# Conditional token mixing followed by a top-two mixture-of-experts layer with residual

A Trainium2 kernel in raw Bass, and a series of changes to it. Each change is traced through the code, then its result is given.

The kernel works on tiles of 128 tokens; its tables are laid out for `NTILE` = 32 tiles in `NG` = 8 groups of four, with `KD` = 8 weight chunks and 8 experts. In the first loop TensorE runs `product` for each tile, VectorE turns the result with `turn_tokens`, and `gate`, `unstack`, `choose`, `ranks`, `slots` and `fill` pick two experts per token and list the tokens of each expert. Seven early tiles of expert 0 follow, then the scheduled tiles: rows are gathered from `y_dram`, turned, split into a high and a low part on ScalarE and VectorE, multiplied by split expert weights, given bias and ReLU, and added into `out` by indirect DMAs. The base value of each `out` row is the token itself, brought by DRAM copies and by stores of the last token tiles from SBUF. Every order between engines is a counted semaphore, and the vector engine orders its own dependent steps through `own`.

## The inputs

The reference program's inputs, by name, type and shape:

~~~text
x: float32 [64, 64, 1024]
itok_B_0_15: int32 [64]
L0_cond_weights: float32 [16, 64, 64]
L0_ffn_W_gate: float32 [1024, 8]
L0_ffn_b_gate: float32 [8]
L0_ffn_W_e: float32 [8, 1024, 1024]
L0_ffn_b_e: float32 [8, 1024]
~~~

## The kernel

This version passes the check below. Parts that the changes do not touch are left out, as marked.

~~~python
from contextlib import ExitStack
import numpy as np
import concourse.bass as bass
from concourse import mybir
from concourse.alu_op_type import AluOpType as ALU
P = 128
F32, F32R, BF16 = mybir.dt.float32, mybir.dt.float32r, mybir.dt.bfloat16
I32, U32, F16 = mybir.dt.int32, mybir.dt.uint32, mybir.dt.float16
ACTF = mybir.ActivationFunctionType
AX = mybir.AxisListType
BANK = 512
class Chain:
    def __init__(self, eng, sem):
        self.eng, self.sem, self.n = eng, sem, 0
    def __call__(self, ins):
        self.n += 1
        ins.then_inc(self.sem, 1)
        self.eng.wait_ge(self.sem, self.n)
def build(nc, x, itok, cond_w, gate_w, gate_b, exp_w, exp_b, out, y_dram, table):
    B, C, D = x.shape
    NCOND = cond_w.shape[0]
    E, _, H = exp_w.shape
    TOK = B * C
    PAIR = P // C
    KD = D // P
    NH = H // BANK
    NTILE = TOK // P
    G = 4
    NG = NTILE // G
    EARLY = 7
    FIRST = 3
    TPE = TOK // P
    NT = 2 * TOK // P + E - 1 + EARLY
    NL = NT + 7
    COLS = E * TPE
    Q = 4
    R = P // Q
    DQ = D // Q
    NB = D // R
    WARM = 40
    LAND = 16 * E
    RUN = G * P
    W = P // 2
    KR = RUN // W
    RAW = 4
    HALF = RAW * H
    SURE = 2 * TOK // P
    OS = 4
# ... lines 49 to 54 left out
    with ExitStack() as ctx:
        def sb(name, shape, dt=F32):
            return ctx.enter_context(nc.sbuf_tensor(name, shape, dt))
        def pb(name, shape, dt=F32):
            return ctx.enter_context(nc.psum_tensor(name, shape, dt))
        def sem(name):
            return ctx.enter_context(nc.semaphore(name))
        with ExitStack() as lent:
            def lend(name, shape, dt=F32):
                return lent.enter_context(nc.sbuf_tensor(name, shape, dt))
# ... lines 65 to 67 left out
        with ExitStack() as lent:
# ... lines 69 to 71 left out
            LT = lend("LT", [P, P])
# ... lines 73 to 120 left out
        before = raw[:, 2, G * P + P:G * P + P + P // 2].bitcast(BF16)
        ones = raw[:, 2, G * P + P + P // 2:G * P + 2 * P].bitcast(BF16)
        spare = bias[:, 0:COLS]
        count_i = bias[:, COLS:COLS + P].bitcast(I32)
        zero = bias[0:1, H:2 * H]
        chunk = [raw[:, 0, :], raw[:, 1, :], bias[:, 0:H], bias[:, H:2 * H]]
        fetched = [raw[:, 0, :], raw[:, 1, :]]
        early_t = bias[:, H:2 * H]
        taken = [G * P + 2 * P]
        def small(n):
            at = taken[0]
            taken[0] += n
            assert taken[0] <= H
            return raw[:, 2, at:at + n]
        rev = small(E)
        rev_i = small(E).bitcast(I32)
        top = small(Q)
# ... lines 138 to 151 left out
        words = idx_all[:, :, :].rearrange("p a c -> p (a c)").bitcast(F32)
        used = [0]
        def word(n, parts=P):
            at = used[0]
            used[0] += n
            return words[0:parts, at:at + n]
        L2 = word(Q * E).rearrange("p (g e) -> p g e", g=Q)
        eq = word(Q * E).rearrange("p (g e) -> p g e", g=Q)
        oh = word(2 * Q * E).rearrange("p (r g e) -> p r g e", r=2, g=Q)
        picked = word(2 * Q * E).rearrange("p (r g e) -> p r g e", r=2, g=Q)
        ge_at = words[0:1, used[0]:used[0] + NL * (E - 1)]
        cond = word(B, parts=1).bitcast(I32)
        ge = ge_at.rearrange("p (t e) -> p t e", t=NL)
        assert used[0] - B + NL * (E - 1) <= COLS * Q
# ... lines 166 to 172 left out
        psG = pb("psG", [P, BANK])
        psR = pb("psR", [P, BANK])
        ranks_at, sums_at = slice(0, Q * E), slice(2 * Q * E, 3 * Q * E)
        psX = pb("psX", [P, BANK])
        psL = pb("psL", [P, BANK])
        total_at, from_at = slice(Q * E, Q * E + E), slice(0, Q)
        s_xin = [sem(f"s_xin{i}") for i in range(2 * G)]
        s_xout = [sem(f"s_xout{i}") for i in range(G)]
        s_yout = [sem(f"s_yout{i}") for i in range(G)]
        s_raw0 = [sem(f"s_raw0{i}") for i in range(RAW)]
        s_raw = [sem(f"s_raw{i}") for i in range(RAW)]
        s_copy = [sem(f"s_copy{i}") for i in range(2)]
        s_sc = [sem(f"s_sc{i}") for i in range(NG)]
        s_first = [sem(f"s_first{i}") for i in range(EARLY)]
        s_yx = [sem(f"s_yx{i}") for i in range(2)]
        s_from = sem("s_from")
        s_run, s_fill2, s_list = sem("s_run"), sem("s_fill2"), sem("s_list")
# ... lines 190 to 193 left out
        s_wg, s_g, s_LT, s_u = sem("s_wg"), sem("s_g"), sem("s_LT"), sem("s_u")
        s_mask, s_rank, s_rr, s_sched = sem("s_mask"), sem("s_rank"), sem("s_rr"), sem("s_sched")
        s_hi, s_split, s_bias = sem("s_hi"), sem("s_split"), sem("s_bias")
        s_to, s_pad, s_same = sem("s_to"), sem("s_pad"), sem("s_same")
        s_zt, s_ahi, s_alo, s_mm = sem("s_zt"), sem("s_ahi"), sem("s_alo"), sem("s_mm")
        s_bo, s_out, s_add = sem("s_bo"), sem("s_out"), sem("s_add")
        s_tab, s_idx, s_ixg, s_ixs, s_sp, s_step = (
            sem("s_tab"), sem("s_idx"), sem("s_ixg"), sem("s_ixs"), sem("s_sp"), sem("s_step"))
        STORES = range(NTILE - G, NTILE)
        left = range(0, NTILE - G, 2)
        SPLITS = {5: 0, 7: 1, 10: 2, 13: 3, 16: 4, 19: 5, 23: 6, 26: 7}
        GATE = {G * g + 5: g for g in range(NG - 1)}
        GATE2 = {G * g + 6: g for g in range(NG - 1)}
        UNSTACK = {G * g + 7: g for g in range(NG - 1)}
        RANKS = {G * g + 9: g for g in range(NG - 2)}
        FILL = {G * g + 11: g for g in range(NG - 2)}
        LIST = {G * g + 12: g for g in range(NG - 3)}
        READS = {G * t + 15: t for t in range(G)}
        FROM = {G * t + 19: t for t in range(G)}
        HIGH = G * G * P
        X = 2 * G
        def x_at(s):
            return rows[:, s, :] if s < G else more_x[:, s - G, :]
        def tile(i, c):
            return i * 4 + c, i * 2 + c // 2, c % 4
        def turns(t):
            n, half, m = t
            return half - (2 if m % 2 else 3)
        def out_of(t):
            n, half, m = t
            return o_first[:, n, :] if isinstance(n, int) and n < FIRST else o_sb[m]
        def guard(eng):
            n = eng.value_load(tiles_n[0:1, 0:1], min_val=SURE, max_val=NT)
            def there(t, do):
                with eng.If(n > t):
                    do()
            return there
        def always(t, do):
            do()
        with nc.Block() as block:
            @block.sync
            def _(sp):
                def load(n):
                    sp.dma_start(x_at(n % X), x_rows[n * P:(n + 1) * P, :]).then_inc(s_xin[n % X], 16)
                def store(n):
                    sp.wait_ge(s_xin[n % X], n // X * 16 + 16)
                    sp.dma_start(out[n * P:(n + 1) * P, :], x_at(n % X)).then_inc(s_xout[n % G], 16)
                def read_first(t):
                    sp.wait_ge(s_sc[t], LAND)
                    for q in range(Q):
                        sp.dma_start(first[q * R:(q + 1) * R, t, :], slots_by[:, t, :]).then_inc(s_first[t], 16)
                at = [sp.alloc_register(f"start{e}") for e in range(E)]
                def table_out(g):
# ... lines 247 to 256 left out
                def load_bias(e):
                    sp.dma_start(bias[:, bass.ds((e % 2) * H, H)],
                                 exp_b[bass.ds(e, 1), :].rearrange("o h -> (o h)").partition_broadcast(P)
                                 ).then_inc(s_bias, 16)
                def load_chunk(e, k):
                    sp.dma_start(raw[:, k % RAW, :], w_rows[bass.ds(e * D + k * P, P), :]).then_inc(s_raw[k % RAW], 16)
                def copy(c):
                    if c >= 2:
                        sp.wait_ge(s_copy[c % 2], c // 2 * 16)
                    at = slice(left[c] * P, (left[c] + 2) * P)
                    sp.dma_start(out[at, :].rearrange("(o r) d -> r o d", o=2),
                                 x_rows[at, :].rearrange("(o r) d -> r o d", o=2)).then_inc(s_copy[c % 2], 16)
                sp.dma_start(cond, itok).then_inc(s_cond, 16)
                for n in range(X):
# ... lines 271 to 273 left out
                for n in range(NTILE):
                    if n in STORES:
                        store(n)
                    elif n + X < NTILE:
                        sp.wait_ge(s_y, n + 1)
                        load(n + X)
                    if n in LIST:
                        table_out(LIST[n])
                    if n in READS:
                        read_first(READS[n])
                sp.wait_ge(s_y, NTILE - 2)
                copy(0)
                copy(1)
# ... lines 287 to 299 left out
                for c in range(6, len(left)):
                    copy(c)
                sp.wait_ge(s_alo, EARLY)
                sp.wait_ge(s_bias, 16)
                load_bias(1)
                sp.wait_ge(s_zt, EARLY)
                sp.wait_ge(s_sched, 1)
                sp.wait_ge(s_bd, NTILE * PAIR)
                for k in range(KD):
                    if k >= RAW:
                        sp.wait_ge(s_split, KD + k - RAW + 1)
                    load_chunk(1, k)
                with sp.Fori(2, E, 1) as e:
                    for k in range(KD):
                        sp.wait_ge(s_split, e * KD + (k - RAW + 1))
                        sp.sem_inc(s_sp, 1)
                        load_chunk(e, k)
# ... lines 317 to 323 left out
            def _(pool):
# ... lines 325 to 341 left out
                pool.dma_start(y_dram[0:1, :], zero).then_inc(s_spare, 16)
                pool.dma_start(zeros_at, spare.bitcast(U32)).then_inc(s_fill, 16)
                for q in range(Q):
                    pool.dma_start(wgc[:, q * KD:(q + 1) * KD, :],
                                   gate_w.rearrange("(k q i) e -> q i k e", k=KD, q=Q)[q]).then_inc(s_gw, 16)
                def load_first(k):
                    if k < RAW:
                        pool.wait_ge(s_y, 2 * k + 1)
                    if k == 2:
                        pool.wait_ge(s_fill, 16)
                        pool.wait_ge(s_const, 3)
                    if k == 3:
                        pool.wait_ge(s_spare, 16)
                    if k >= RAW:
                        pool.wait_ge(s_split, k - RAW + 1)
                    pool.dma_start(chunk[k % RAW], w_rows[k * P:(k + 1) * P, :]).then_inc(s_raw0[k % RAW], 16)
                def early(t):
                    if t < 2:
                        pool.wait_ge(s_split, RAW + t + 1)
                    else:
                        pool.wait_ge(s_zt, t - 1)
                    for s in range(G):
                        pool.wait_ge(s_yout[s], 16 * (t + 1))
                    pool.wait_ge(s_from, t + 1)
                    for a in range(Q):
                        pool.indirect_dma_start(
                            out=fetched[t % 2][:, a * DQ:(a + 1) * DQ], out_offset=None,
                            in_=y_parts[0:(1 + (t + 1) * G * P) * Q, :],
                            in_offset=bass.IndirectOffsetOnAxis(ap=from_q[:, t, a:a + 1], axis=0)
                            ).then_inc(s_yx[t % 2], 16)
                def gather(t):
                    n, half, m = t
                    slot = m % 2
                    c = pool.value_load(tile_c[0:1, bass.ds(n, 1)], min_val=0, max_val=COLS - 1)
                    nc.gpsimd.tensor_copy(idx_g[:, slot, :].unsqueeze(2), idx_all[:, :, bass.ds(c, 1)]).then_inc(s_ixg, 1)
                    pool.wait_ge(s_ixg, n - (EARLY - 1))
                    pool.sem_inc(s_step, 1)
                    for a in range(Q):
                        pool.indirect_dma_start(
                            out=rows[:, slot, a * DQ:(a + 1) * DQ], out_offset=None, in_=y_parts[0:(1 + TOK) * Q, :],
                            in_offset=bass.IndirectOffsetOnAxis(ap=idx_g[:, slot, a:a + 1], axis=0)
                            ).then_inc(s_yg[slot], 16)
                def regather(t):
                    pool.wait_ge(s_zt, t[0] - 1)
                    gather(t)
                def scatter_early(t):
                    for j in range(2):
                        pool.wait_ge(s_copy[j], (t + 1) * 16)
                    if t:
                        pool.wait_ge(s_add, t * 16)
                    pool.wait_ge(s_out, t + 1)
                    pool.wait_ge(s_to, t + 1)
                    pool.indirect_dma_start(
                        out=out, out_offset=bass.IndirectOffsetOnAxis(ap=first_to[:, t:t + 1], axis=0),
                        in_=out_of(tile(0, t)), in_offset=None, compute_op=ALU.add).then_inc(s_add, 16)
                def scatter(t):
                    n, half, m = t
                    pool.wait_ge(s_add, n * 16)
                    c = pool.value_load(tile_c[0:1, bass.ds(n, 1)], min_val=0, max_val=COLS - 1)
                    nc.gpsimd.tensor_copy(idx_s[:, m:m + 1], idx_row[:, bass.ds(c, 1)]).then_inc(s_ixs, 1)
                    pool.wait_ge(s_ixs, n - (EARLY - 1))
                    pool.wait_ge(s_out, n + 1)
                    pool.sem_inc(s_step, 1)
                    pool.indirect_dma_start(
                        out=out, out_offset=bass.IndirectOffsetOnAxis(ap=idx_s[:, m:m + 1], axis=0),
                        in_=o_sb[m], in_offset=None, compute_op=ALU.add).then_inc(s_add, 16)
                for k in range(RAW):
                    load_first(k)
                load_first(4)
                load_first(5)
                load_first(6)
                load_first(7)
                early(0)
                early(1)
                early(2)
                early(3)
                early(4)
                pool.wait_ge(s_pad, 16)
                scatter_early(0)
                early(5)
                scatter_early(1)
                early(6)
                scatter_early(2)
                pool.wait_ge(s_y, NTILE - G)
                pool.wait_ge(s_idx, 1)
                gather(tile(0, EARLY))
# ... lines 428 to 447 left out
            def _(pe):
                def product(n, j):
# ... lines 450 to 453 left out
                    for h in range(D // BANK):
                        last = nc.tensor.matmul(psO[j % 2][:, h * BANK:(h + 1) * BANK], bd[:, j % G, :],
                                                x_at(j)[:, h * BANK:(h + 1) * BANK], start=True, stop=True)
                    last.then_inc(s_y, 1)
                def gate(g, odd, half):
                    if half == 0:
                        if not (isinstance(g, int) and g == 0):
                            pe.wait_ge(s_LT, g)
                        pe.wait_ge(s_turn, g * G + G)
                    for b in range(half * (NB // 2), (half + 1) * (NB // 2)):
                        j = b % Q
                        last = nc.tensor.matmul(psG[j * R:(j + 1) * R, 0:P], wgb[:, b, :], turned[:, odd, b, :],
                                                start=(b < Q), stop=(b >= NB - Q), skip_group_check=True,
                                                tile_position=(0, j * R))
                    if half:
                        last.then_inc(s_g, 1)
                def fill(g):
                    pe.wait_ge(s_run, g + 1)
                    if g:
                        pe.wait_ge(s_list, g)
                    for c in range(2 * Q):
                        last = nc.tensor.matmul(psL[0:E * KR, 0:W], run_hot[:, c, :, :].rearrange("p e k -> p (e k)"),
                                                place_hot[:, c, :], start=(c == 0), stop=(c == 2 * Q - 1))
                    last.then_inc(s_fill2, 1)
                def unstack(g):
# ... lines 479 to 481 left out
                    nc.tensor.matmul(psR[:, sums_at], LT[:, :], stack[:, :], start=True, stop=False)
                    nc.tensor.matmul(psR[:, sums_at], ones_f[0:1, :], gb, start=False, stop=True).then_inc(s_u, 1)
                def ranks(g):
                    pe.wait_ge(s_mask, g + 1)
                    for a in range(Q - 1):
                        nc.tensor.matmul(psR[:, (a + 1) * E:Q * E].rearrange("p (a e) -> p a e", e=E), ones,
                                         mask[:, a:a + 1, :].to_broadcast([P, Q - 1 - a, E]), start=(a == 0),
                                         stop=False, skip_group_check=True)
                    nc.tensor.matmul(psR[:, ranks_at], before, mask[:, :, :].rearrange("p a e -> p (a e)"),
                                     start=False, stop=True, skip_group_check=True)
                    for a in range(Q):
                        last = nc.tensor.matmul(psR[:, total_at], ones, mask[:, a, :], start=(a == 0), stop=(a == Q - 1))
                    last.then_inc(s_rank, 1)
                def products(t, ps, e, slot, ks=range(KD), hooks={}):
                    n, half, m = t
                    p = m % 2
# ... lines 498 to 512 left out
                def early_products(t, ks=range(KD), hooks={}):
                    if ks[0] == 0:
                        pe.wait_ge(s_alo, t + 1)
                        pe.wait_ge(s_split, RAW)
                        if t >= 2:
                            pe.wait_ge(s_bo, t - 1)
                        else:
                            pe.wait_ge(s_yc, NTILE - 1 + t)
                    products(tile(0, t), psO[t % 2], 0, 0, ks, hooks)
                def all_products(t):
# ... lines 523 to 525 left out
                    pe.wait_ge(s_alo, n + 1)
                    pe.wait_ge(s_split, e * KD + RAW)
                    pe.wait_ge(s_bo, n - 1)
                    products(t, psO[m % 2], e, slot)
# ... lines 530 to 532 left out
                for n in range(NTILE):
                    product(n, n % X)
                    if n == G - 1:
                        pe.wait_ge(s_gw, 16 * Q)
                        pe.wait_ge(s_same, 1)
                        nc.tensor.matmul(psX[:, 0:NB * E], spread[0:R, :], wgc[:, :, :].rearrange("p b e -> p (b e)"),
                                         start=True, stop=True).then_inc(s_gr, 1)
                    if n == G + 1:
                        pe.wait_ge(s_wg, 1)
# ... lines 542 to 544 left out
                    if n in UNSTACK:
                        unstack(UNSTACK[n])
                    if n in RANKS:
                        ranks(RANKS[n])
                    if n in GATE:
                        gate(GATE[n], GATE[n] % 2, 0)
                    if n in FILL:
                        fill(FILL[n])
                early_products(0, hooks={3: lambda: ranks(NG - 2), 4: lambda: gate(NG - 1, 1, 0),
                                         5: lambda: gate(NG - 1, 1, 1), 7: lambda: unstack(NG - 1)})
                early_products(1, hooks={0: lambda: fill(NG - 2), 2: lambda: ranks(NG - 1), 7: lambda: fill(NG - 1)})
                early_products(2)
                early_products(3)
# ... lines 558 to 570 left out
            def _(act):
# ... lines 572 to 576 left out
                def conditions(g):
                    act.load(regs, cond[0:1, g * (G * PAIR):(g + 1) * (G * PAIR)])
# ... lines 579 to 584 left out
                def y_out(n):
                    s = n % G
                    act.wait_ge(s_y, n + 1)
                    if n >= G:
                        act.wait_ge(s_yout[s], n // G * 16)
# ... lines 590 to 599 left out
                def split_first(k):
                    act.wait_ge(s_raw0[k % RAW], (k // RAW + 1) * 16)
                    nc.scalar.copy(w_hi[:, k * H:(k + 1) * H], chunk[k % RAW]).then_inc(s_hi, 1)
                def split_hi(h):
                    for k in range(RAW):
                        at = ((h + 2) % 4) * HALF + k * H
                        act.wait_ge(s_raw[k], h * 16 + 16)
                        nc.scalar.copy(w_hi[:, bass.ds(at, H)], raw[:, k, :]).then_inc(s_hi, 1)
                def relu(t):
                    n, half, m = t
                    act.wait_ge(s_bo, n + 1)
                    nc.scalar.activation(out_of(t), out_of(t), ACTF.Relu, scale=0.5).then_inc(s_out, 1)
                def early_hi(t):
                    act.wait_ge(s_zt, t + 1)
                    if t >= 2:
                        act.wait_ge(s_mm, t - 1)
                    nc.scalar.copy(a_hi[:, t % 2, :], early_t).then_inc(s_ahi, 1)
                def parts(t):
                    n, half, m = t
                    act.wait_ge(s_zt, n + 1)
                    act.wait_ge(s_mm, n - 1)
                    nc.scalar.copy(a_hi[:, m % 2, :], ys[:, m % 2, :]).then_inc(s_ahi, 1)
# ... lines 622 to 628 left out
                for n in range(NTILE):
# ... lines 630 to 638 left out
                    if n == NTILE - 4:
                        early_hi(0)
                early_hi(1)
                logits_out(NG - 1)
                relu(tile(0, 0))
                early_hi(2)
                relu(tile(0, 1))
                early_hi(3)
                for g in range(NG):
                    act.wait_ge(s_sc[g], LAND)
                act.wait_ge(s_yout[0], 16 * NG)
                act.wait_ge(s_turn, NTILE)
                for q in range(Q):
                    act.dma_start(ys[q * R:(q + 1) * R, 0, :].rearrange("p (b w) -> p b w", w=P).bitcast(U32),
                                  slots_all).then_inc(s_tab, 16)
                early_hi(4)
                relu(tile(0, 2))
                relu(tile(0, 3))
                early_hi(5)
                relu(tile(0, 4))
                early_hi(6)
                relu(tile(0, 5))
                reg = act.alloc_register("split_a")
                act.reg_mov(reg, 0)
# ... lines 663 to 666 left out
                def needed(n):
                    e = act.value_load(tile_e[0:1, bass.ds(n, 1)], min_val=0, max_val=E - 1)
                    split_to(act.snap(e * 2))
                def ahead(n):
                    to = act.value_load(tile_s[0:1, bass.ds(n, 1)], min_val=0, max_val=2 * E)
                    with act.If(act.snap(reg) < to):
                        split_hi(act.snap(reg))
                        act.reg_add(reg, reg, 1)
# ... lines 675 to 693 left out
            def _(dve):
                own = Chain(dve, s_dve)
                V = nc.vector
# ... lines 697 to 700 left out
                dve.wait_ge(s_const, 1)
                V.tensor_copy(it_f, it_i)
                own(V.tensor_scalar(empty_to[:, :], short_i[:, :], float(TOK + 1), None, ALU.add))
                own(V.tensor_scalar(short_i[:, :], short_i[:, :], 5, None, ALU.logical_shift_right))
                own(V.tensor_copy(part_q[:, :], short_i[:, :]))
                own(V.tensor_copy(rev[:, :], rev_i[:, :]))
                own(V.tensor_scalar(less, rev[0:1, :].unsqueeze(1).to_broadcast([1, Q, E]), float(TPE * P),
                                    -float(E * TPE * P), ALU.mult, ALU.add))
                own(V.tensor_tensor(stack[:, :], ident[:, 0:R], ident[:, R:2 * R], ALU.add))
                for j in range(2, Q):
                    own(V.tensor_tensor(stack[:, :], stack[:, :], ident[:, j * R:(j + 1) * R], ALU.add))
                own(V.tensor_copy(spread[:, :].rearrange("p (a i) -> p a i", a=Q), stack[:, :].unsqueeze(1).to_broadcast([P, Q, R])))
                dve.sem_inc(s_same, 1)
                own(V.tensor_reduce(quarter[:, :], ident[:, :].rearrange("p (a i) -> p a i", a=Q), AX.X, ALU.add))
                dve.wait_ge(s_const, 2)
                own(V.tensor_copy(counts[:, :], count_i))
                own(V.tensor_copy(counts_h[:, :], counts[:, :]))
                own(V.tensor_scalar(reach_at[:, :], counts[:, 0:KR + 1], float(W), None, ALU.mult))
                own(V.tensor_copy(toks[:, :], toks_i[:, :]))
                own(V.tensor_scalar(skip[:, :], part_q[:, :], float(P - R), None, ALU.mult))
                own(V.tensor_scalar(toks[:, :], toks[:, :], skip[:, :], None, ALU.add))
                own(V.tensor_scalar(starts[:, 0, :], less[:, 0, :], -1.0, None, ALU.mult))
                dve.sem_inc(s_const, 1)
                GE = [P, Q, E]
                revb = rev[:, :].unsqueeze(1).to_broadcast(GE)
                def turn_tokens(n):
                    s, g = n % G, n // G
                    dve.wait_ge(s_yc, n + 1)
                    if g >= 2:
                        dve.wait_ge(s_g, g - 1)
                    V.transpose(turned[:, g % 2, :, s * R:(s + 1) * R],
                                ys[:, s, :].rearrange("p (b i) -> p b i", i=R)).then_inc(s_turn, 1)
                def gate_blocks():
                    dve.wait_ge(s_gr, 1)
                    for a in range(Q):
                        at = slice(a * R, (a + 1) * R)
                        own(V.tensor_copy(wgb[at, :, a * E:(a + 1) * E],
                                          psX[at, 0:NB * E].rearrange("p (b e) -> p b e", e=E)))
                    dve.sem_inc(s_wg, 1)
# ... lines 740 to 743 left out
                def split_lo(h):
                    for k in range(RAW):
                        at = ((h + 2) % 4) * HALF + k * H
                        dve.wait_ge(s_hi, (h + 2) * RAW + (k + 1))
                        V.tensor_tensor(w_lo[:, bass.ds(at, H)], raw[:, k, :], w_hi[:, bass.ds(at, H)],
                                        ALU.subtract).then_inc(s_split, 1)
                def choose(g):
                    dve.wait_ge(s_u, g + 1)
                    for r in range(2):
                        src = (psR[:, sums_at].rearrange("p (a e) -> p a e", e=E), L2)[r]
                        own(V.tensor_reduce(top[:, :], src, AX.X, ALU.max))
                        own(V.tensor_tensor(eq, src, top[:, :].unsqueeze(2).to_broadcast(GE), ALU.is_ge))
                        own(V.tensor_tensor(eq, eq, revb, ALU.mult))
                        own(V.tensor_reduce(w12[:, r, :], eq, AX.X, ALU.max))
                        own(V.tensor_tensor(oh[:, r, :, :], w12[:, r, :].unsqueeze(2).to_broadcast(GE), revb,
                                            ALU.is_equal))
                        if r == 0:
                            own(V.scalar_tensor_tensor(L2, oh[:, 0, :, :], -3.0e38, src, ALU.mult, ALU.add))
                    own(V.tensor_tensor(mask[:, :, :], oh[:, 0, :, :], oh[:, 1, :, :], ALU.add))
                    dve.sem_inc(s_mask, 1)
                def slots(g):
                    dve.wait_ge(s_rank, g + 1)
                    own(V.tensor_tensor(picked, oh, psR[:, ranks_at].rearrange("p (a e) -> p a e", e=E).unsqueeze(1)
                                        .to_broadcast([P, 2, Q, E]), ALU.mult))
                    own(V.tensor_reduce(place[:, :, :], picked, AX.X, ALU.add))
                    own(V.tensor_tensor(so_far, so_far, psR[0:1, total_at], ALU.add))
                    dve.sem_inc(s_rr, 1)
                    if g:
                        dve.wait_ge(s_fill2, g)
                    each = place.rearrange("p r a -> p (r a)")
                    shape = [P, 2 * Q, KR + 1]
                    own(V.tensor_tensor(reach[:, :, :], each.unsqueeze(2).to_broadcast(shape),
                                        reach_at[:, :].unsqueeze(1).to_broadcast(shape), ALU.is_ge))
                    own(V.tensor_reduce(high, reach[:, :, 1:KR], AX.X, ALU.add))
                    own(V.scalar_tensor_tensor(low, high, -float(W), each, ALU.mult, ALU.add))
                    shape = [P, 2 * Q, W]
                    own(V.tensor_tensor(place_hot[:, :, :], counts_h[:, 0:W].unsqueeze(1).to_broadcast(shape),
                                        low.unsqueeze(2).to_broadcast(shape), ALU.is_equal))
                    own(V.tensor_tensor(high_hot, reach[:, :, 0:KR], reach[:, :, 1:KR + 1], ALU.subtract))
                    shape = [P, 2, Q, KR]
                    hot = high_hot.rearrange("p (r a) k -> p r a k", r=2)
                    own(V.tensor_tensor(hot, hot, toks[:, g % G * Q:(g % G + 1) * Q].unsqueeze(1).unsqueeze(3)
                                        .to_broadcast(shape), ALU.mult))
                    shape = [P, 2 * Q, E, KR]
                    own(V.tensor_tensor(run_hot[:, :, :, :],
                                        oh.rearrange("p r a e -> p (r a) e").unsqueeze(3).to_broadcast(shape),
                                        high_hot.unsqueeze(2).to_broadcast(shape), ALU.mult))
                    dve.sem_inc(s_run, 1)
                    if g < EARLY:
                        own(V.scalar_tensor_tensor(less[:, 0, 0:1], so_far[:, 0:1], float((g + 1) * P), less[:, 0, 0:1],
                                                   ALU.subtract, ALU.min))
                    if g < NG - 1:
                        own(V.tensor_tensor(starts[:, g + 1, :], so_far, less[:, 0, :], ALU.subtract))
# ... lines 797 to 806 left out
                def schedule():
                    own(V.tensor_scalar(cnt_f[:, :], so_far, P - 1, None, ALU.add))
                    own(V.tensor_tensor(cnt_f[:, 0:1], cnt_f[:, 0:1], less[:, 0, 0:1], ALU.subtract))
                    own(V.tensor_copy(cnt_i[:, :], cnt_f[:, :]))
                    own(V.tensor_scalar(ntile_i[:, :], cnt_i[:, :], 7, None, ALU.logical_shift_right))
                    V.tensor_copy(ntile[:, :], ntile_i[:, :])
                    own(V.memset(prefix[:, :, :], 0.0))
                    own(V.tensor_copy(prefix[:, 0, E:2 * E], ntile[:, :]))
                    dist, side = 1, 0
                    while dist < E:
                        own(V.tensor_tensor(prefix[:, 1 - side, E:2 * E], prefix[:, side, E:2 * E],
                                            prefix[:, side, E - dist:2 * E - dist], ALU.add))
                        dist, side = dist * 2, 1 - side
                    base = prefix[:, side, E - 1:2 * E]
                    V.tensor_copy(tiles_n[:, :], base[:, E:E + 1])
                    own(V.tensor_scalar(jump[:, :], ntile[:, :], -1.0, TPE, ALU.mult, ALU.add))
                    SH = [1, NL, E - 1]
                    own(V.tensor_tensor(ge, it_f.unsqueeze(2).to_broadcast(SH),
                                        base[:, 1:E].unsqueeze(1).to_broadcast(SH), ALU.is_ge))
                    own(V.tensor_reduce(sums[:, 0, :], ge, AX.X, ALU.add))
                    own(V.tensor_tensor(ge, ge, jump[:, 0:E - 1].unsqueeze(1).to_broadcast(SH), ALU.mult))
                    own(V.tensor_reduce(sums[:, 1, :], ge, AX.X, ALU.add))
                    V.tensor_copy(tile_e[:, :], sums[:, 0, :])
                    V.tensor_tensor(tile_c[:, :], sums[:, 1, :], it_f, ALU.add)
                    own(V.tensor_scalar(halves, sums[:, 0, :], 1.0, E - 1, ALU.add, ALU.min))
                    own(V.tensor_scalar(tile_s[:, :], halves, 2.0, None, ALU.mult))
                    dve.sem_inc(s_sched, 1)
                def read_from(t):
                    dve.wait_ge(s_first[t], Q * 16)
                    own(V.tensor_scalar(from_q[:, t, :], first[:, t, :], float(Q), part_q[:, :], ALU.mult, ALU.add))
                    dve.sem_inc(s_from, 1)
                def early_out(lo, hi):
                    some = parted[:, 0:hi - lo, :]
                    own(V.tensor_copy(some, first[:, lo:hi, :]))
                    own(V.tensor_tensor(some, some, quarter[:, :].unsqueeze(1).to_broadcast([P, hi - lo, Q]), ALU.mult))
                    own(V.tensor_reduce(first_f[:, lo:hi], some, AX.X, ALU.add))
                    to_out(first_to[:, lo:hi], first_f[:, lo:hi], behind[:, lo:hi])
                    dve.sem_inc(s_to, hi - lo)
                def to_out(to, src, empty):
                    own(V.tensor_scalar(empty, src, 1.0, empty_to[:, :], ALU.is_lt, ALU.mult))
                    own(V.scalar_tensor_tensor(to, src, -1.0, empty, ALU.add, ALU.add))
                def finish(t, e):
                    n, half, m = t
                    dve.wait_ge(s_bias, e * 16 + 16)
                    dve.wait_ge(s_mm, n + 1)
                    V.tensor_tensor(out_of(t), psO[m % 2][:, :], bias[:, bass.ds((e % 2) * H, H)], ALU.add).then_inc(s_bo, 1)
                def finish_early(t):
                    if t < FIRST:
                        dve.wait_ge(s_xout[t + 1], 16)
                    elif t % OS >= 2:
                        dve.wait_ge(s_yout[t % OS], 16 * NG)
                    finish(tile(0, t), 0)
                def turn_early(t):
                    dve.wait_ge(s_yx[t % 2], (t // 2 + 1) * (Q * 16))
                    if t:
                        dve.wait_ge(s_alo, t)
                    else:
                        dve.wait_ge(s_split, KD)
                    V.transpose(early_t.rearrange("p (k a i) -> p k a i", k=KD, a=Q),
                                fetched[t % 2].rearrange("p (a k j) -> p k a j", k=KD, a=Q)).then_inc(s_zt, 1)
                def early_lo(t):
                    dve.wait_ge(s_ahi, t + 1)
                    V.tensor_tensor(a_lo[:, t % 2, :], early_t, a_hi[:, t % 2, :], ALU.subtract).then_inc(s_alo, 1)
                def turn_rows(t):
                    n, half, m = t
                    p = m % 2
                    dve.wait_ge(s_yg[p], turns(t) * (Q * 16))
                    V.transpose(ys[:, p, :].rearrange("p (k a i) -> p k a i", k=KD, a=Q),
                                rows[:, p, :].rearrange("p (a k j) -> p k a j", k=KD, a=Q)).then_inc(s_zt, 1)
                def returned(t):
                    dve.wait_ge(s_alo, t[0] - 1)
                    turn_rows(t)
                def parts(t):
                    n, half, m = t
                    p = m % 2
                    dve.wait_ge(s_ahi, n + 1)
                    V.tensor_tensor(a_lo[:, p, :], ys[:, p, :], a_hi[:, p, :], ALU.subtract).then_inc(s_alo, 1)
                for n in range(NTILE):
                    if n == G:
                        gate_blocks()
                    if n == NTILE - 3:
                        early_lo(0)
                    if n in FROM:
                        read_from(FROM[n])
                    if n in UNSTACK:
                        choose(UNSTACK[n])
                    turn_tokens(n)
                    if n in RANKS:
                        slots(RANKS[n])
                    if n in LIST:
                        list_out(LIST[n])
                    if n in SPLITS:
                        split_first(SPLITS[n])
                    if n == NTILE - 4:
                        turn_early(0)
                list_out(NG - 3)
                slots(NG - 2)
# ... lines 904 to 915 left out
                read_from(5)
                turn_early(3)
                early_lo(3)
                turn_early(4)
                finish_early(2)
                early_lo(4)
                read_from(6)
                schedule()
                dve.wait_ge(s_tab, Q * 16)
                dve.wait_ge(s_yout[1], 16 * NG)
                table_at = [ys[:, i, :].bitcast(U32) for i in range(2)]
                own(V.tensor_copy(table_at[1].rearrange("p (b a j) -> p b a j", a=Q, j=R),
                                  table_at[0].rearrange("p (b j a) -> p b a j", a=Q, j=R)))
                own(V.transpose(table_at[0].rearrange("p (a b i) -> p b a i", a=Q, i=R),
                                table_at[1].rearrange("p (b a j) -> p b a j", a=Q, j=R)))
# ... lines 931 to 934 left out
                for q in range(Q):
                    at = slice(q * R, (q + 1) * R)
                    own(V.tensor_copy(ys[at, 1, 0:COLS].rearrange("p (i b) -> p i b", i=R),
                                      ys[at, 0, q * COLS:(q + 1) * COLS].bitcast(U32).rearrange("p (b i) -> p i b", i=R)))
                to_out(idx_row[:, :], ys[:, 1, 0:COLS], ys[:, 1, COLS:2 * COLS])
                dve.sem_inc(s_idx, 1)
                finish_early(3)
                turn_early(5)
                early_lo(5)
                early_out(4, EARLY)
                finish_early(4)
                turn_early(6)
                early_lo(6)
                finish_early(5)
                reg = dve.alloc_register("split_v")
                dve.reg_mov(reg, 0)
# ... lines 951 to 958 left out
                def ahead(n):
                    to = dve.value_load(tile_s[0:1, bass.ds(n, 1)], min_val=0, max_val=2 * E)
                    with dve.If(dve.snap(reg) < to):
                        split_lo(dve.snap(reg))
                        dve.reg_add(reg, reg, 1)
                def finish_last(t):
                    e = needed(t[0])
                    dve.wait_ge(s_add, (t[0] - (OS - 1)) * 16)
                    finish(t, e)
                def step(i, c, run):
                    v = i * 4 + c
                    run(v - 1, lambda: (run(v, lambda: (parts(tile(i, c)),
                                                        run(v + 1, lambda: returned(tile(i, c + 1))))),
                                        finish_last(tile(i, c - 1)),
                                        run(v, lambda: ahead(v))))
                turn_rows(tile(0, EARLY))
                parts(tile(0, EARLY))
                dve.wait_ge(s_xout[0], 16)
                dve.wait_ge(s_add, FIRST * 16)
                ahead(EARLY)
                turn_rows(tile(0, EARLY + 1))
                finish_early(EARLY - 1)
                parts(tile(0, EARLY + 1))
                returned(tile(0, EARLY + 2))
                finish_last(tile(0, EARLY))
                ahead(EARLY + 1)
# ... lines 985 to 992 left out
_INS = ["x", "itok_B_0_15", "L0_cond_weights", "L0_ffn_W_gate", "L0_ffn_b_gate", "L0_ffn_W_e", "L0_ffn_b_e"]
def kernel(**inputs):
# ... lines 995 to 1000 left out
    for name in _INS:
# ... lines 1002 to 1005 left out
        aps.append(nc.dram_tensor(f"in_{name}", a.shape, _mybir.dt.from_np(a.dtype), kind="ExternalInput").ap())
# ... lines 1007 to 1009 left out
    out = nc.dram_tensor("out", (tokens + P, features), F32, kind="ExternalOutput").ap()
    y_dram = nc.dram_tensor("y_rows", (tokens + P, features), F32).ap()
    table = nc.dram_tensor("slot_table", (experts * tokens, 1), U32).ap()
# ... lines 1013 to 1016 left out
~~~

## The check

Each version is built for the chip and then run in the instruction-level simulator with its race detector on. The run must end, and the outputs must be finite and agree with the reference within bounds. A version can fail by a data race (a PSUM bank conflict among them), a semaphore race, a deadlock, NaN or inf, wrong values, a read of memory that it has not written, or a refusal by the build. The simulator fills memory that was never written with NaN and refuses most reads of bytes that still belong to an earlier tile.

## Change 1, to the kernel above

~~~diff
--- before.py
+++ after.py
@@ -155,8 +155,9 @@
             at = used[0]
             used[0] += n
             return words[0:parts, at:at + n]
-        L2 = word(Q * E).rearrange("p (g e) -> p g e", g=Q)
-        eq = word(Q * E).rearrange("p (g e) -> p g e", g=Q)
+        sorted8 = word(Q * E).rearrange("p (g e) -> p g e", g=Q)
+        each_e = word(E)
+        found8 = word(Q * E).bitcast(U32).rearrange("p (g e) -> p g e", g=Q)
         oh = word(2 * Q * E).rearrange("p (r g e) -> p r g e", r=2, g=Q)
         picked = word(2 * Q * E).rearrange("p (r g e) -> p r g e", r=2, g=Q)
         ge_at = words[0:1, used[0]:used[0] + NL * (E - 1)]
@@ -199,6 +200,7 @@
         s_bo, s_out, s_add = sem("s_bo"), sem("s_out"), sem("s_add")
         s_tab, s_idx, s_ixg, s_ixs, s_sp, s_step = (
             sem("s_tab"), sem("s_idx"), sem("s_ixg"), sem("s_ixs"), sem("s_sp"), sem("s_step"))
+        CHUNK_AT = [1, 3, 6, 9, 12, 15, 18, 21]
         STORES = range(NTILE - G, NTILE)
         left = range(0, NTILE - G, 2)
         SPLITS = {5: 0, 7: 1, 10: 2, 13: 3, 16: 4, 19: 5, 23: 6, 26: 7}
@@ -345,8 +347,7 @@
                     pool.dma_start(wgc[:, q * KD:(q + 1) * KD, :],
                                    gate_w.rearrange("(k q i) e -> q i k e", k=KD, q=Q)[q]).then_inc(s_gw, 16)
                 def load_first(k):
-                    if k < RAW:
-                        pool.wait_ge(s_y, 2 * k + 1)
+                    pool.wait_ge(s_y, CHUNK_AT[k])
                     if k == 2:
                         pool.wait_ge(s_fill, 16)
                         pool.wait_ge(s_const, 3)
@@ -410,8 +411,8 @@
                 load_first(4)
                 load_first(5)
                 load_first(6)
+                early(0)
                 load_first(7)
-                early(0)
                 early(1)
                 early(2)
                 early(3)
@@ -644,6 +645,8 @@
                 early_hi(2)
                 relu(tile(0, 1))
                 early_hi(3)
+                early_hi(4)
+                relu(tile(0, 2))
                 for g in range(NG):
                     act.wait_ge(s_sc[g], LAND)
                 act.wait_ge(s_yout[0], 16 * NG)
@@ -721,8 +724,6 @@
                 own(V.tensor_scalar(toks[:, :], toks[:, :], skip[:, :], None, ALU.add))
                 own(V.tensor_scalar(starts[:, 0, :], less[:, 0, :], -1.0, None, ALU.mult))
                 dve.sem_inc(s_const, 1)
-                GE = [P, Q, E]
-                revb = rev[:, :].unsqueeze(1).to_broadcast(GE)
                 def turn_tokens(n):
                     s, g = n % G, n // G
                     dve.wait_ge(s_yc, n + 1)
@@ -749,16 +750,16 @@
                                         ALU.subtract).then_inc(s_split, 1)
                 def choose(g):
                     dve.wait_ge(s_u, g + 1)
-                    for r in range(2):
-                        src = (psR[:, sums_at].rearrange("p (a e) -> p a e", e=E), L2)[r]
-                        own(V.tensor_reduce(top[:, :], src, AX.X, ALU.max))
-                        own(V.tensor_tensor(eq, src, top[:, :].unsqueeze(2).to_broadcast(GE), ALU.is_ge))
-                        own(V.tensor_tensor(eq, eq, revb, ALU.mult))
-                        own(V.tensor_reduce(w12[:, r, :], eq, AX.X, ALU.max))
-                        own(V.tensor_tensor(oh[:, r, :, :], w12[:, r, :].unsqueeze(2).to_broadcast(GE), revb,
-                                            ALU.is_equal))
-                        if r == 0:
-                            own(V.scalar_tensor_tensor(L2, oh[:, 0, :, :], -3.0e38, src, ALU.mult, ALU.add))
+                    each = psR[:, sums_at].rearrange("p (a e) -> p a e", e=E)
+                    for a in range(Q - 1):
+                        V.max(sorted8[:, a, :], each[:, a, :])
+                    own(V.max(sorted8[:, Q - 1, :], each[:, Q - 1, :]))
+                    for a in range(Q - 1):
+                        V.max_index(found8[:, a, :], sorted8[:, a, :], each[:, a, :])
+                    own(V.max_index(found8[:, Q - 1, :], sorted8[:, Q - 1, :], each[:, Q - 1, :]))
+                    own(V.tensor_tensor(oh, found8[:, :, 0:2].rearrange("p a r -> p r a").unsqueeze(3)
+                                        .to_broadcast([P, 2, Q, E]),
+                                        each_e[:, :].unsqueeze(1).unsqueeze(1).to_broadcast([P, 2, Q, E]), ALU.is_equal))
                     own(V.tensor_tensor(mask[:, :, :], oh[:, 0, :, :], oh[:, 1, :, :], ALU.add))
                     dve.sem_inc(s_mask, 1)
                 def slots(g):
@@ -886,11 +887,11 @@
                         gate_blocks()
                     if n == NTILE - 3:
                         early_lo(0)
-                    if n in FROM:
-                        read_from(FROM[n])
                     if n in UNSTACK:
                         choose(UNSTACK[n])
                     turn_tokens(n)
+                    if n in FROM:
+                        read_from(FROM[n])
                     if n in RANKS:
                         slots(RANKS[n])
                     if n in LIST:
@@ -921,6 +922,10 @@
                 early_lo(4)
                 read_from(6)
                 schedule()
+                early_out(4, EARLY)
+                finish_early(3)
+                turn_early(5)
+                early_lo(5)
                 dve.wait_ge(s_tab, Q * 16)
                 dve.wait_ge(s_yout[1], 16 * NG)
                 table_at = [ys[:, i, :].bitcast(U32) for i in range(2)]
@@ -938,10 +943,6 @@
                                       ys[at, 0, q * COLS:(q + 1) * COLS].bitcast(U32).rearrange("p (b i) -> p i b", i=R)))
                 to_out(idx_row[:, :], ys[:, 1, 0:COLS], ys[:, 1, COLS:2 * COLS])
                 dve.sem_inc(s_idx, 1)
-                finish_early(3)
-                turn_early(5)
-                early_lo(5)
-                early_out(4, EARLY)
                 finish_early(4)
                 turn_early(6)
                 early_lo(6)
~~~

The change replaces the reduce-and-compare top-two selection with V.max and V.max_index, retimes first-chunk loads with CHUNK_AT, and moves or adds early steps on several engines. Two things are to be checked: whether each_e holds the expert numbers when choose compares found8 with it, and whether early_hi and relu run exactly once per early tile, in step with s_ahi and s_out.

`each_e = word(E)` reserves words 32 to 39 of `idx_all`, behind the 32 words of `sorted8`. The name is new with this diff, which prints it twice: in that reservation and as the second operand of the `ALU.is_equal` in `choose`. `word` only hands out a view, and the comparison only reads it. The lines that stored into these words, as `eq`, are deleted. `choose(0)`, at n = 7 of the vector loop, therefore reads part of `idx_all` before any expert number is put there.

On the scalar engine `early_hi(4)` and `relu(tile(0, 2))` now stand before the `s_sc` waits, and the old pair after the `slots_all` transfers stays. `early_hi(4)` runs twice, so `s_ahi` is 6 before `early_hi(5)`, and `early_lo(5)` could pass too soon. The second `relu` halves tile 2 again and puts `s_out` one ahead.

That fault lies behind the scalar engine's `NTILE` loop. `ranks(0)`, at n = 9 on TensorE, already waits for `choose(0)`, so the read of unwritten words is met first.

Verdict: it reads memory that it has not written, or goes out of bounds.

Result: the version read memory that it had not written, or went out of bounds.

~~~text
RuntimeError: Attempt to read data for sbuf tensor idx_all (id: 32) accessed memory that's uninitialized
~~~

## Change 2, to the kernel above

~~~diff
--- before.py
+++ after.py
@@ -199,6 +199,7 @@
         s_bo, s_out, s_add = sem("s_bo"), sem("s_out"), sem("s_add")
         s_tab, s_idx, s_ixg, s_ixs, s_sp, s_step = (
             sem("s_tab"), sem("s_idx"), sem("s_ixg"), sem("s_ixs"), sem("s_sp"), sem("s_step"))
+        CHUNK_AT = [1, 3, 6, 9, 12, 15, 18, 21]
         STORES = range(NTILE - G, NTILE)
         left = range(0, NTILE - G, 2)
         SPLITS = {5: 0, 7: 1, 10: 2, 13: 3, 16: 4, 19: 5, 23: 6, 26: 7}
@@ -345,8 +346,7 @@
                     pool.dma_start(wgc[:, q * KD:(q + 1) * KD, :],
                                    gate_w.rearrange("(k q i) e -> q i k e", k=KD, q=Q)[q]).then_inc(s_gw, 16)
                 def load_first(k):
-                    if k < RAW:
-                        pool.wait_ge(s_y, 2 * k + 1)
+                    pool.wait_ge(s_y, CHUNK_AT[k])
                     if k == 2:
                         pool.wait_ge(s_fill, 16)
                         pool.wait_ge(s_const, 3)
~~~

The change makes every load_first(k) wait for an s_y count from the new list CHUNK_AT, where only the first RAW chunks waited before. Two things are to be checked: whether PE reaches each s_y count in CHUNK_AT without needing the chunk which that count holds back, and whether every buffer in chunk is free when its load_first starts under the new waits.

`CHUNK_AT` asks for counts 1, 3, 6, 9, 12, 15, 18 and 21, which end with products 0, 2, 5, 8, 11, 14, 17 and 20. `SPLITS` puts the splits of these chunks at iterations 5, 7, 10, 13, 16, 19, 23 and 26, five or six later. `product` multiplies `bd[:, j % G, :]` by `x_at(j)`, not a chunk of `w_rows`. Between products, `gate` at 4g + 5 waits for `turn_tokens(4g + 3)`, `ranks` at 4g + 9 for `choose(g)` of 4g + 7, and `fill` at 4g + 11 for `slots(g)` of 4g + 9, each two iterations back. Every count is reached while the split of its own chunk lies ahead.

For the first four chunks the counts 1, 3, 6, 9 are no lower than `2 * k + 1`, which gives 1, 3, 5, 7. The waits on `s_fill`, `s_const` and `s_spare` still guard the two halves of `bias`. Chunks 4 to 7 keep `pool.wait_ge(s_split, k - RAW + 1)`, so each enters a buffer after chunk k - 4 has been split. The added counts only delay a load.

Verdict: it passes the check.

Result: the version passed the check.

## Change 3, to the kernel above

~~~diff
--- before.py
+++ after.py
@@ -155,8 +155,9 @@
             at = used[0]
             used[0] += n
             return words[0:parts, at:at + n]
-        L2 = word(Q * E).rearrange("p (g e) -> p g e", g=Q)
-        eq = word(Q * E).rearrange("p (g e) -> p g e", g=Q)
+        sorted8 = word(Q * E).rearrange("p (g e) -> p g e", g=Q)
+        each_e = word(E)
+        found8 = word(Q * E).bitcast(U32).rearrange("p (g e) -> p g e", g=Q)
         oh = word(2 * Q * E).rearrange("p (r g e) -> p r g e", r=2, g=Q)
         picked = word(2 * Q * E).rearrange("p (r g e) -> p r g e", r=2, g=Q)
         ge_at = words[0:1, used[0]:used[0] + NL * (E - 1)]
@@ -644,6 +645,8 @@
                 early_hi(2)
                 relu(tile(0, 1))
                 early_hi(3)
+                early_hi(4)
+                relu(tile(0, 2))
                 for g in range(NG):
                     act.wait_ge(s_sc[g], LAND)
                 act.wait_ge(s_yout[0], 16 * NG)
@@ -651,8 +654,6 @@
                 for q in range(Q):
                     act.dma_start(ys[q * R:(q + 1) * R, 0, :].rearrange("p (b w) -> p b w", w=P).bitcast(U32),
                                   slots_all).then_inc(s_tab, 16)
-                early_hi(4)
-                relu(tile(0, 2))
                 relu(tile(0, 3))
                 early_hi(5)
                 relu(tile(0, 4))
@@ -704,6 +705,7 @@
                 own(V.tensor_scalar(short_i[:, :], short_i[:, :], 5, None, ALU.logical_shift_right))
                 own(V.tensor_copy(part_q[:, :], short_i[:, :]))
                 own(V.tensor_copy(rev[:, :], rev_i[:, :]))
+                own(V.tensor_scalar(each_e[:, :], rev[:, :], -1.0, float(E), ALU.mult, ALU.add))
                 own(V.tensor_scalar(less, rev[0:1, :].unsqueeze(1).to_broadcast([1, Q, E]), float(TPE * P),
                                     -float(E * TPE * P), ALU.mult, ALU.add))
                 own(V.tensor_tensor(stack[:, :], ident[:, 0:R], ident[:, R:2 * R], ALU.add))
@@ -721,8 +723,6 @@
                 own(V.tensor_scalar(toks[:, :], toks[:, :], skip[:, :], None, ALU.add))
                 own(V.tensor_scalar(starts[:, 0, :], less[:, 0, :], -1.0, None, ALU.mult))
                 dve.sem_inc(s_const, 1)
-                GE = [P, Q, E]
-                revb = rev[:, :].unsqueeze(1).to_broadcast(GE)
                 def turn_tokens(n):
                     s, g = n % G, n // G
                     dve.wait_ge(s_yc, n + 1)
@@ -749,16 +749,16 @@
                                         ALU.subtract).then_inc(s_split, 1)
                 def choose(g):
                     dve.wait_ge(s_u, g + 1)
-                    for r in range(2):
-                        src = (psR[:, sums_at].rearrange("p (a e) -> p a e", e=E), L2)[r]
-                        own(V.tensor_reduce(top[:, :], src, AX.X, ALU.max))
-                        own(V.tensor_tensor(eq, src, top[:, :].unsqueeze(2).to_broadcast(GE), ALU.is_ge))
-                        own(V.tensor_tensor(eq, eq, revb, ALU.mult))
-                        own(V.tensor_reduce(w12[:, r, :], eq, AX.X, ALU.max))
-                        own(V.tensor_tensor(oh[:, r, :, :], w12[:, r, :].unsqueeze(2).to_broadcast(GE), revb,
-                                            ALU.is_equal))
-                        if r == 0:
-                            own(V.scalar_tensor_tensor(L2, oh[:, 0, :, :], -3.0e38, src, ALU.mult, ALU.add))
+                    each = psR[:, sums_at].rearrange("p (a e) -> p a e", e=E)
+                    for a in range(Q - 1):
+                        V.max(sorted8[:, a, :], each[:, a, :])
+                    own(V.max(sorted8[:, Q - 1, :], each[:, Q - 1, :]))
+                    for a in range(Q - 1):
+                        V.max_index(found8[:, a, :], sorted8[:, a, :], each[:, a, :])
+                    own(V.max_index(found8[:, Q - 1, :], sorted8[:, Q - 1, :], each[:, Q - 1, :]))
+                    own(V.tensor_tensor(oh, found8[:, :, 0:2].rearrange("p a r -> p r a").unsqueeze(3)
+                                        .to_broadcast([P, 2, Q, E]),
+                                        each_e[:, :].unsqueeze(1).unsqueeze(1).to_broadcast([P, 2, Q, E]), ALU.is_equal))
                     own(V.tensor_tensor(mask[:, :, :], oh[:, 0, :, :], oh[:, 1, :, :], ALU.add))
                     dve.sem_inc(s_mask, 1)
                 def slots(g):
@@ -886,11 +886,11 @@
                         gate_blocks()
                     if n == NTILE - 3:
                         early_lo(0)
-                    if n in FROM:
-                        read_from(FROM[n])
                     if n in UNSTACK:
                         choose(UNSTACK[n])
                     turn_tokens(n)
+                    if n in FROM:
+                        read_from(FROM[n])
                     if n in RANKS:
                         slots(RANKS[n])
                     if n in LIST:
@@ -921,6 +921,10 @@
                 early_lo(4)
                 read_from(6)
                 schedule()
+                early_out(4, EARLY)
+                finish_early(3)
+                turn_early(5)
+                early_lo(5)
                 dve.wait_ge(s_tab, Q * 16)
                 dve.wait_ge(s_yout[1], 16 * NG)
                 table_at = [ys[:, i, :].bitcast(U32) for i in range(2)]
@@ -938,10 +942,6 @@
                                       ys[at, 0, q * COLS:(q + 1) * COLS].bitcast(U32).rearrange("p (b i) -> p i b", i=R)))
                 to_out(idx_row[:, :], ys[:, 1, 0:COLS], ys[:, 1, COLS:2 * COLS])
                 dve.sem_inc(s_idx, 1)
-                finish_early(3)
-                turn_early(5)
-                early_lo(5)
-                early_out(4, EARLY)
                 finish_early(4)
                 turn_early(6)
                 early_lo(6)
~~~

The change selects the top two experts with V.max and V.max_index against a new row each_e, and moves several early-tile steps on the scalar and vector engines. Two things are to be checked: whether sorted8, found8 and each_e are complete and agree in numbering when choose builds oh, and whether the moved early_hi, relu, finish_early and turn_early calls leave no circular wait.

`each_e` is stored as `E - rev`, after `own` has awaited the copy into `rev`. `less` scales the same difference, negated, into each expert's slot base, so `each_e` holds 0 to E - 1, the numbering of `V.max_index`. `sorted8`, `each_e` and `found8` take words 0 to 31, 32 to 39 and 40 to 71. Of four `V.max` calls, then four `V.max_index` calls, only the last of each four goes through `own`. The Trainium skill's page "PSUM — Partial Sum Buffer" calls the VectorE queue strict FIFO, and `schedule` in the passing kernel already lets one `own` cover the plain `V.tensor_copy` into `ntile` ahead of it, so that wait covers all four before `oh` is built.

`early_hi(4)` needs `s_zt` 5 from `turn_early(4)` and `s_mm` 3; `relu(tile(0, 2))` needs `s_bo` 3 from `finish_early(2)`. Both vector steps precede `early_lo(4)`. `finish_early(3)` and `turn_early(5)` raise `s_bo` to 4 and `s_zt` to 6 ahead of `early_lo(5)`, which needs `early_hi(5)`. The passing kernel above has nothing between `schedule()` and the `s_tab` wait, so all vector work behind the scalar engine's `s_sc` waits is issued by `schedule()`, ahead of `early_lo(5)`. Pool's `early(5)`, which `turn_early(5)` awaits, stands behind `scatter_early(0)`, whose `s_out` 1 comes from `relu(tile(0, 0))`, ahead of the `s_sc` waits. No circle remains.

Verdict: it passes the check.

Result: the version passed the check.

## Change 4, on top of change 3

~~~diff
--- before.py
+++ after.py
@@ -38,6 +38,7 @@
     DQ = D // Q
     NB = D // R
     WARM = 40
+    KEEP = 9
     LAND = 16 * E
     RUN = G * P
     W = P // 2
@@ -126,6 +127,7 @@
         chunk = [raw[:, 0, :], raw[:, 1, :], bias[:, 0:H], bias[:, H:2 * H]]
         fetched = [raw[:, 0, :], raw[:, 1, :]]
         early_t = bias[:, H:2 * H]
+        wide = place_hot[:, :, :].rearrange("p c w -> p (c w)")
         taken = [G * P + 2 * P]
         def small(n):
             at = taken[0]
@@ -200,6 +202,7 @@
         s_bo, s_out, s_add = sem("s_bo"), sem("s_out"), sem("s_add")
         s_tab, s_idx, s_ixg, s_ixs, s_sp, s_step = (
             sem("s_tab"), sem("s_idx"), sem("s_ixg"), sem("s_ixs"), sem("s_sp"), sem("s_step"))
+        CHUNK_AT = [1, 3, 6, 9, 12, 15, 18, 21]
         STORES = range(NTILE - G, NTILE)
         left = range(0, NTILE - G, 2)
         SPLITS = {5: 0, 7: 1, 10: 2, 13: 3, 16: 4, 19: 5, 23: 6, 26: 7}
@@ -346,8 +349,7 @@
                     pool.dma_start(wgc[:, q * KD:(q + 1) * KD, :],
                                    gate_w.rearrange("(k q i) e -> q i k e", k=KD, q=Q)[q]).then_inc(s_gw, 16)
                 def load_first(k):
-                    if k < RAW:
-                        pool.wait_ge(s_y, 2 * k + 1)
+                    pool.wait_ge(s_y, CHUNK_AT[k])
                     if k == 2:
                         pool.wait_ge(s_fill, 16)
                         pool.wait_ge(s_const, 3)
@@ -411,8 +413,8 @@
                 load_first(4)
                 load_first(5)
                 load_first(6)
+                early(0)
                 load_first(7)
-                early(0)
                 early(1)
                 early(2)
                 early(3)
@@ -549,6 +551,9 @@
                         ranks(RANKS[n])
                     if n in GATE:
                         gate(GATE[n], GATE[n] % 2, 0)
+                    if n == NTILE - 1:
+                        for _ in range(KEEP):
+                            nc.tensor.matmul(psX[:, :], ones, wide, start=True, stop=True)
                     if n in FILL:
                         fill(FILL[n])
                 early_products(0, hooks={3: lambda: ranks(NG - 2), 4: lambda: gate(NG - 1, 1, 0),
~~~

The change adds KEEP matmuls from wide, a view of place_hot, into psX after the last product, gates first-chunk loads with CHUNK_AT, and puts early(0) before load_first(7). Two things are to be checked: whether the KEEP matmuls' reads of place_hot are ordered against the writes in slots, and whether psX holds nothing still needed when they write it.

The KEEP matmuls stand in TensorE's iteration `n == NTILE - 1`, above `if n in FILL`, and read all of `place_hot` through `wide`. `FILL` gives that iteration `fill(NG - 3)`, whose `pe.wait_ge(s_run, g + 1)` is its wait for `slots(NG - 3)`; the KEEP reads come in front of it. On the vector engine `slots(NG - 3)` runs at n = NTILE - 3. Before writing `place_hot` it waits for `s_rank` NG - 2, from `ranks(NG - 3)` in TensorE iteration NTILE - 3, and `s_fill2` NG - 3, from `fill(NG - 4)` in iteration NTILE - 5. Both increments precede the KEEP matmuls. TensorE can thus be reading `place_hot` while the `ALU.is_equal` of `slots(NG - 3)` writes it.

`psX` is read by `gate_blocks`, whose copies go through `own` before `s_wg` is raised; TensorE awaits `s_wg` at `n == G + 1`. That write is ordered.

The products go to `psX`, while `fill` uses `psL` and still awaits `s_run`, so a chip's token lists would be unharmed. The race detector refuses the unordered read and write all the same.

Verdict: it fails with a data race.

Result: the version failed with a data race.

~~~text
RaceCondition: Single-core race (core 0)
WRITE(place_hot) without proper synchronization with prior op READ(place_hot) which is PE instruction #440, but this WRITE is only synchronized with PE instructions through #393.
Prior Instruction I-2261 :  PE Matmult out=[dt.float32@psX_set:[[512, 128], [1, 512]]] in=[dt.float16@place_hot_set:[[512, 128], [1, 512]], dt.bfloat16@raw_set+5504:[[8192, 128], [1, 128]]] start_tensor_calc=True stop_tensor_calc=True tile_size=(128, 128) tile_position=(0, 0) 
Current Instruction I-7429 : DVE TensorTensor wait:S[s_dve]>=122 out=[dt.float16@place_hot_set:[[512, 128], [1, 512]]] in=[dt.float16@counts_h_set:[[128, 128], [0, 8], [1, 64]], dt.float16@raw_set+5704:[[8192, 128], [1, 8], [0, 64]]] op=AluOpType.is_equal  update:S[s_dve]++1
~~~

## Change 5, on top of change 3

~~~diff
--- before.py
+++ after.py
@@ -645,8 +645,6 @@
                 early_hi(2)
                 relu(tile(0, 1))
                 early_hi(3)
-                early_hi(4)
-                relu(tile(0, 2))
                 for g in range(NG):
                     act.wait_ge(s_sc[g], LAND)
                 act.wait_ge(s_yout[0], 16 * NG)
@@ -886,11 +884,11 @@
                         gate_blocks()
                     if n == NTILE - 3:
                         early_lo(0)
+                    if n in FROM:
+                        read_from(FROM[n])
                     if n in UNSTACK:
                         choose(UNSTACK[n])
                     turn_tokens(n)
-                    if n in FROM:
-                        read_from(FROM[n])
                     if n in RANKS:
                         slots(RANKS[n])
                     if n in LIST:
~~~

The change removes the early_hi(4) and relu(tile(0, 2)) calls that precede the s_sc waits, and puts read_from back ahead of choose and turn_tokens. Two things are to be checked: whether s_ahi and s_out still reach every count that early_lo, scatter_early and later steps wait for, and whether read_from's wait on s_first can end before that iteration's turn_tokens has run.

The version it starts from calls `early_hi(4)` and `relu(tile(0, 2))` once each, in the lines deleted here. `early_hi(0)` to `early_hi(3)` bring `s_ahi` to 4, and the scalar engine's next compute step is `relu(tile(0, 3))`, which waits for `s_bo` 4. On the vector engine `finish_early(2)` brings `s_bo` to 3, and `early_lo(4)` then waits for `s_ahi` 5. The next `s_ahi` increment is in `early_hi(5)`, behind that `relu`; the next `s_bo` increment is in `finish_early(3)`, behind that `early_lo`. Each engine waits for the other.

Tile 2 also loses its ReLU and `s_out` one count. Pool reaches `scatter_early(2)` only after `early(6)`, which needs `s_from` 7 from `read_from(6)`, itself behind `early_lo(4)`, so the circle closes first.

`read_from(t)` runs at n = 4t + 19 and needs `read_first(t)` from SP iteration 4t + 15. SP needs at most `s_y` 4t + 16 by then, and the last `gate` wait before that product, at 4t + 13, needs `s_turn` 4t + 12. `turn_tokens(4t + 19)` is not required; this move is harmless.

Verdict: it deadlocks.

Result: the version deadlocked.

~~~text
DeadlockException: Deadlock detected!
simulate(): machine quiescent with 8 timeline(s) still parked — deadlock:
  Core 0: DVE waits for ACT, ACT waits for DVE.
  The program has branches, so an instruction said to be still to come may never run.
  Core 0: DVE is stuck at I-7589 (TensorTensor, kernel.py:867): s_ahi (Sem180) is 4 and must be >= 5. ACT I-5569 (TensorCopy, kernel.py:617) would add 1, but comes 2 instructions after I-5566, where ACT is stuck; 11 more instructions would add to it.
  Core 0: ACT is stuck at I-5566 (Activation, kernel.py:612): s_bo (Sem183) is 3 and must be >= 4. DVE I-7645 (TensorTensor, kernel.py:850) would add 1, but comes 31 instructions after I-7589, where DVE is stuck; 12 more instructions would add to it.
[cut]
~~~

## Change 6, on top of change 3

~~~diff
--- before.py
+++ after.py
@@ -38,6 +38,7 @@
     DQ = D // Q
     NB = D // R
     WARM = 40
+    KEEP = 16
     LAND = 16 * E
     RUN = G * P
     W = P // 2
@@ -126,6 +127,7 @@
         chunk = [raw[:, 0, :], raw[:, 1, :], bias[:, 0:H], bias[:, H:2 * H]]
         fetched = [raw[:, 0, :], raw[:, 1, :]]
         early_t = bias[:, H:2 * H]
+        wide = raw[:, 2, G * P + P:G * P + 2 * P].bitcast(BF16)
         taken = [G * P + 2 * P]
         def small(n):
             at = taken[0]
@@ -411,8 +413,8 @@
                 load_first(4)
                 load_first(5)
                 load_first(6)
+                early(0)
                 load_first(7)
-                early(0)
                 early(1)
                 early(2)
                 early(3)
@@ -549,6 +551,9 @@
                         ranks(RANKS[n])
                     if n in GATE:
                         gate(GATE[n], GATE[n] % 2, 0)
+                    if n == NTILE - 1:
+                        for _ in range(KEEP):
+                            nc.tensor.matmul(psX[:, 0:2 * P], ones, wide, start=True, stop=True)
                     if n in FILL:
                         fill(FILL[n])
                 early_products(0, hooks={3: lambda: ranks(NG - 2), 4: lambda: gate(NG - 1, 1, 0),
~~~

The change adds KEEP matmuls from wide, a constant part of raw, into psX after the last product, and puts early(0) before load_first(7). Two things are to be checked: whether the part of raw under wide is fully written and not overwritten while the KEEP matmuls read it, and whether early(0)'s waits can all end before load_first(7) is issued.

`wide` spans words `G * P + P` to `G * P + 2 * P` of `raw[:, 2]`: `before` is the first 64 and `ones` the last 64. `ranks(0)`, in TensorE iteration 9, already uses both whole, long before `n == NTILE - 1`. `chunk` and `fetched` lie in `raw[:, 0]`, `raw[:, 1]` and `bias`, and `small` starts past `wide`. `load_chunk(1, 2)` overwrites this row behind `sp.wait_ge(s_alo, EARLY)`. The seventh `s_alo` comes from `early_lo(6)`, issued after `slots(NG - 2)`, which awaits `ranks(NG - 2)`, a hook of `early_products(0)` behind the KEEP matmuls. The Trainium skill's page "TensorE: Matmul & The Clock Gate" says matmuls complete in program order, so the reads have ended.

`early(0)` waits for `s_split` 5, one store on each `s_yout`, and `s_from` 1. The split of chunk 4 stands at iteration 16 in `SPLITS`, and `read_from(0)` runs at iteration 19, fed by `read_first(0)` of SP iteration 15. Chunks 0 to 4, due by then, are issued ahead of `early(0)`, as are 5 and 6. Chunk 7 is due at iteration 26, so `load_first(7)` still precedes its use.

Verdict: it passes the check.

Result: the version passed the check.

## Change 7, on top of change 6

~~~diff
--- before.py
+++ after.py
@@ -38,7 +38,7 @@
     DQ = D // Q
     NB = D // R
     WARM = 40
-    KEEP = 16
+    KEEP = 9
     LAND = 16 * E
     RUN = G * P
     W = P // 2
@@ -202,6 +202,7 @@
         s_bo, s_out, s_add = sem("s_bo"), sem("s_out"), sem("s_add")
         s_tab, s_idx, s_ixg, s_ixs, s_sp, s_step = (
             sem("s_tab"), sem("s_idx"), sem("s_ixg"), sem("s_ixs"), sem("s_sp"), sem("s_step"))
+        CHUNK_AT = [1, 3, 6, 9, 12, 15, 18, 21]
         STORES = range(NTILE - G, NTILE)
         left = range(0, NTILE - G, 2)
         SPLITS = {5: 0, 7: 1, 10: 2, 13: 3, 16: 4, 19: 5, 23: 6, 26: 7}
@@ -348,8 +349,7 @@
                     pool.dma_start(wgc[:, q * KD:(q + 1) * KD, :],
                                    gate_w.rearrange("(k q i) e -> q i k e", k=KD, q=Q)[q]).then_inc(s_gw, 16)
                 def load_first(k):
-                    if k < RAW:
-                        pool.wait_ge(s_y, 2 * k + 1)
+                    pool.wait_ge(s_y, CHUNK_AT[k])
                     if k == 2:
                         pool.wait_ge(s_fill, 16)
                         pool.wait_ge(s_const, 3)
~~~

The change lowers KEEP from 16 to 9 and makes every load_first(k) wait for an s_y count from the new list CHUNK_AT. Two things are to be checked: whether each s_y count in CHUNK_AT is reached without the chunk it holds back, with early(0) ahead of load_first(7), and whether each buffer in chunk is free when its load_first starts.

The counts 1, 3, 6, 9, 12, 15, 18 and 21 end with products 0, 2, 5, 8, 11, 14, 17 and 20, while `SPLITS` uses the chunks at iterations 5, 7, 10, 13, 16, 19, 23 and 26. `gate`, `ranks` and `fill` wait for vector steps two iterations back, so no count needs its own chunk. `early(0)` stands between chunks 6 and 7; it needs `s_split` 5, from the split at iteration 16, and `s_from` 1, from `read_from(0)` at 19. Chunks 0 to 6 are issued by then. `load_first(7)` follows with `s_y` 21, from product 20, six iterations ahead of its split. `KEEP` changes only how many matmuls run, and they raise no semaphore.

For chunks 0 to 3 the new counts are at least the old 1, 3, 5, 7, and the `s_fill`, `s_const` and `s_spare` waits remain. Chunks 4 to 7 keep `s_split` 1 to 4, which frees the buffer of chunk k - 4. `early(0)` writes `raw[:, 0]` only after chunk 4 there is split, and chunk 7 goes to `bias[:, H:2 * H]`, which `turn_early(0)` rewrites after `s_split` reaches `KD`. Each buffer is free on entry.

Verdict: it passes the check.

Result: the version passed the check.
